# A change to a kernel

A Trainium2 kernel in raw Bass. Each change is traced through the code before it is run; then its result is given, and at the end why.

## The inputs

The reference program's inputs, by name, type and shape:

~~~text
x: float32 [384, 1024]
src: int32 [6528]
dst: int32 [6528]
edge_type_5: int32 [6528]
L0_gnn_edge_type_weights: float32 [4]
L0_gnn_wq: float32 [1024, 1024]
L0_gnn_bq: float32 [1024]
L0_gnn_wk: float32 [1024, 1024]
L0_gnn_bk: float32 [1024]
L0_gnn_wv: float32 [1024, 1024]
L0_gnn_bv: float32 [1024]
L0_gnn_wiq: float32 [1024, 1024]
L0_gnn_biq: float32 [1024]
L0_gnn_wik: float32 [1024, 1024]
L0_gnn_bik: float32 [1024]
L0_gnn_wiv: float32 [1024, 1024]
L0_gnn_biv: float32 [1024]
L0_gnn_wo: float32 [1024, 1024]
L0_gnn_bo: float32 [1024]
L0_ffn_clip_x: float32 [1]
L0_ffn_clip_down: float32 [1]
L0_ffn_w_gate: float32 [352, 1024]
L0_ffn_w_up: float32 [352, 1024]
L0_ffn_w_down: float32 [1024, 352]
~~~

## The kernel

This version passes the check below. Parts that the changes do not touch are left out, as marked.

~~~python
from contextlib import ExitStack
import concourse.bass as bass
from concourse import mybir
F32 = mybir.dt.float32
F32R = mybir.dt.float32r
BF16 = mybir.dt.bfloat16
F16 = mybir.dt.float16
I32 = mybir.dt.int32
I8 = mybir.dt.int8
ALU = mybir.AluOpType
ACT = mybir.ActivationFunctionType
X_AXIS = mybir.AxisListType.X
AXES = (X_AXIS, mybir.AxisListType.XY)
P = 128
N = 384
NT = N // P
C = 1024
KT = C // P
D = 64
HC = C // 2
E = 6528
EC = 56
GROUPS = 13
LISTS = 3
PER_LIST = E // P // LISTS
I_F = 352
I_TILES = [(0, P), (P, P), (2 * P, I_F - 2 * P)]
IT = len(I_TILES)
RING = 4
STAGE = 4
PIECES = [slice(q * C // 4, (q + 1) * C // 4) for q in range(4)]
CV, CIV, CQ, CK, CPAIR, CO = 0, 8, 16, 24, 32, 48
CHUNKS = 56
BACK = 31
AHEAD = 2
TURNED_BACK = (4, 5, 6, 7)
MAGIC = 1.5 * 2.0 ** 23
HALF = 1536.0
HALF_BITS = 0x6600
NO_EDGE = -1e30
LEAST_WEIGHT = 1e-30
QMAX = 127.0
LN_EPS = 1e-5
ROOT_C = 32.0
SCALE = 1.0 / D ** 0.5
BIAS_V, BIAS_Q, BIAS_K, BIAS_IQ, BIAS_IK, BIAS_IV = (KT * i for i in range(6))
def gnn_ffn(nc, x, weights, biases, bias_o, edge_cols, edge_rows, edge_w, clips,
            w_gate_up, w_down, codes, out):
    with ExitStack() as ctx:
        def sb(name, shape, dt):
            return ctx.enter_context(nc.sbuf_tensor(name, shape, dt))
        def sem(name):
            return ctx.enter_context(nc.semaphore(name))
        X = sb("X", [P, NT, C], F32)
        XT = [sb(f"XT{i}", [P, KT, N], F32R) for i in range(2)]
        AT = [sb(f"AT{i}", [P, KT, N], F32R) for i in range(2)]
        QT = [sb(f"QT{i}", [P, KT, N], F32R) for i in range(2)]
        V2 = sb("V2", [P, NT, C], F32)
        stage = sb("stage", [P, STAGE, C], F32)
        ring = [sb(f"ring{i}", [P, RING, C], F32R) for i in range(2)]
        scratch = sb("scratch", [P, 3 * NT * N], F32)
        PT = [[sb(f"PT{h}{i}", [P, NT, N], F32R) for i in range(2)] for h in range(2)]
        Q2 = [[sb(f"Q2{b}{i}", [P, N], F32R) for i in range(2)] for b in range(2)]
        K2 = [sb(f"K2{i}", [P, N], F32R) for i in range(2)]
        ROWS = [slice(h * D, h * D + D) for h in range(2)]
        VA = [sb(f"VA{h}", [P, NT, P], F32R) for h in range(2)]
        guT = sb("guT", [P, KT, 2 * I_F], BF16)
        wdN = sb("wdN", [P, KT, I_F], BF16)
        ident = sb("ident", [P, P], F32)
        wide = sb("wide", [P, 5 * P], BF16)
        tri = sb("tri", [P, P], BF16)
        place = sb("place", [P, EC], I32)
        last_stats = sb("last_stats", [P, 3, 6], F32)
        bounds = sb("bounds", [P, 4], F32)
        bias = sb("bias", [P, 6 * KT], F32)
        edges = sb("edges", [P, 3, EC], I32)
        erow = sb("erow", [2 * EC, P], I32)
        rows = sb("rows", [2 * EC, P], F16)
        sel = sb("sel", [2 * EC, EC], F16)
        later = sb("later", [P, 8, P], BF16)
        turner = sb("turner", [P, P], F16)
        minus = sb("minus", [P, 1], F32)
        eps = sb("eps", [P, 1], F32)
        unclip = sb("unclip", [P, 1], F32)
        scaled_inv = sb("scaled_inv", [P, NT], F32)
        fsc = sb("fsc", [P, 3, 2 * 4, 2], F32)
        ecol = sb("ecol", [P, 8, EC], F32)
        dup = sb("dup", [P, EC], F32)
        diag = sb("diag", [P, P], F32)
        ew = sb("ew", [P, 8, 4], F32)
        clip = sb("clip", [P, 4, 2], F32)
        stats = sb("stats", [P, NT, 2, 6], F32)
        mv = sb("mv", [P, NT, 2], F32)
        rs = sb("rs", [P, 7, NT], F32)
        sums = sb("sums", [P, 3], F32)
# ... lines 96 to 101 left out
        PS = ctx.enter_context(nc.psum_tensor("PS", [P, 8, HC], F32))
        PROJ, TPOSE, OUT = 0, 2, 1
        def score_bank(p, h, m):
            return 2 + h * NT + m if p < 7 else 2 + (2 * m + h) % 4
        def turn_bank(p, h, m):
            return 2 + h * NT + m if p < 7 else 2 + (h * NT + m) % 4
        INNER_V = ((7, 6, 5), (0, 1, 4))
        KEYS = 4
# ... lines 110 to 113 left out
        FFN_BUF = (2, 0, 1, 2, 0, 1, 0, 1)
        FFN_LANDED = (32, 32, 32, 48, 64, 64, 96, 80)
        SM = [scratch[:, h * NT * N:(h + 1) * NT * N].rearrange("p (t n) -> p t n", t=NT) for h in range(2)]
        mask = scratch[:, 2 * NT * N:3 * NT * N].rearrange("p (t n) -> p t n", t=NT)
        bo_bc = scratch[:, C + I_F:2 * C + I_F]
        at = KT * N // 2
# ... lines 120 to 130 left out
        row_part = [V2[:, m, 0:HC] for m in range(NT)]
        blank = scratch[:, 3 * C:3 * C + N].rearrange("p (a n) -> p a n", a=1)
        tables = [scratch[:, 0:NT * N], scratch[:, NT * N:2 * NT * N],
                  PT[0][0][:, :, :].rearrange("p t n -> p (t n)").bitcast(F32)]
        mask_flat = scratch[:, 2 * NT * N:3 * NT * N]
        gu_ps = PS[:, 2, :].bitcast(F16).rearrange("p (k i) -> p k i", k=KT)
        DN_BANK = (6, 2, 0)
        wdT = stage[:, 2:4, :].rearrange("p s c -> p (s c)").bitcast(BF16)[:, 0:IT * C].rearrange("p (i c) -> p i c", i=IT)
        def dn_ps(i):
            return PS[:, DN_BANK[i], :].bitcast(BF16)
        WO, GATE, UP, DOWN, RED = ((0, 6), (7, 4), (5, (2, 4))), (2, 5, 1), (0, 7, 3), ((6, 2, 3, 4), (0, 5, 1, 7)), (5, 4)
        DIRECT, SPREAD = (5, 1, 7), 2
        ROW_PIECES = (slice(0, HC // 2), slice(HC // 2, HC))
        TURNED = ((1, 0, 7), (3, 6, 4))
        V_BANK = (7, 6, 0, 1, 0, 1, 0, 1)
        FIRST = (4, 5, 6, 0, 1, 2, 3, 7)
        def x_turned(k):
            return PS[:, k, 0:N].rearrange("p (m n) -> p m n", m=NT) if k < 7 else PS[:, 4:4 + NT, N:HC]
        xt_tile = [[XT[i][:, k, :].rearrange("p (m n) -> p m n", m=NT) for k in range(KT)] for i in range(2)]
        def wo_chunk(c):
            if c < RING:
                return [ring[i][:, c, :] for i in range(2)]
            area, at_c = (QT, (c - RING) * C) if c < 7 else (AT, 0)
            return [area[i][:, :, :].rearrange("p k n -> p (k n)")[:, at_c:at_c + C] for i in range(2)]
        def turned(hf, m):
            return PS[:, TURNED[hf][m], :].rearrange("p (k n) -> p k n", k=4)
        stage_in = [sem(f"stage_in{i}") for i in range(STAGE)]
        w_high = sem("w_high")
        w_low = sem("w_low")
        w_used = sem("w_used")
        x_in = [sem(f"x_in{i}") for i in range(NT)]
        edges_in = sem("edges_in")
        small_in = sem("small_in")
        bc_in = sem("bc_in")
        bo_added = sem("bo_added")
        consts = sem("consts")
        dve_chain = sem("dve_chain")
        act_chain = sem("act_chain")
        sums_in = sem("sums_in")
        var_ready = sem("var_ready")
        root_ready = sem("root_ready")
        y_ready = sem("y_ready")
        t_full = sem("t_full")
        t_high = sem("t_high")
        t_low = sem("t_low")
        proj_high = sem("proj_high")
        proj_low = sem("proj_low")
        acc_free = sem("acc_free")
        rows_ready = sem("rows_ready")
        cols_ready = sem("cols_ready")
        blank_ready = sem("blank_ready")
        kind_ready = sem("kind_ready")
        codes_blank = [sem(f"codes_blank{b}") for b in range(LISTS)]
        place_ready = sem("place_ready")
        scattered = [sem(f"scattered{b}") for b in range(LISTS)]
        code_back = [sem(f"code_back{b}") for b in range(LISTS)]
        pool_chain = sem("pool_chain")
        key_full = sem("key_full")
        key_used = sem("key_used")
        ffn_in = [sem(f"ffn_in{i}") for i in range(3)]
        iv_full = sem("iv_full")
# ... lines 192 to 240 left out
        class Chain:
            def __init__(self, eng, s):
                self.eng, self.sem, self.n = eng, s, 0
            def link(self, ins):
                ins.then_inc(self.sem, 1)
                self.n = self.n + 1
            def join(self):
                self.eng.wait_ge(self.sem, self.n)
            def step(self, ins):
                self.link(ins)
                self.join()
        block = ctx.enter_context(nc.Block())
        @block.sync
        def _(sp):
            def load(c, slot):
                sp.dma_start(stage[:, slot, :], weights[bass.ds(c, 1), :, :].rearrange("c p n -> p (c n)")
                             ).then_inc(stage_in[slot], 16)
            def load_ffn(s, taken):
                if taken:
                    sp.wait_ge(ffn_evac, taken)
                i, j = s // 4, s % 4
                buf = FFN_BUF[s]
                if j < IT:
                    sp.dma_start(gu_in[buf], w_gate_up[IT * i + j:IT * i + j + 1, :, :].rearrange(
                        "s p (b n) -> p (s b) n", b=2)).then_inc(ffn_in[buf], 16)
                sp.dma_start(dn_in[buf], w_down[s:s + 1, :, :].rearrange("s p n -> p (s n)")
                             ).then_inc(ffn_in[buf], 16)
            for t in range(NT):
                sp.dma_start(X[:, t, :], x[t * P:(t + 1) * P, :]).then_inc(x_in[t], 16)
            for c in range(STAGE):
                load(c, c)
            sp.wait_ge(blank_ready, 1)
            for b in range(LISTS):
                sp.dma_start(codes[b].rearrange("(m p n) -> p m n", m=NT, p=P), blank.to_broadcast([P, NT, N])
                             ).then_inc(codes_blank[b], 16)
            def chunks(first, last):
                with sp.Fori(first // STAGE, last // STAGE) as i:
                    for j in range(STAGE):
                        sp.wait_ge(w_low, STAGE * i + (j - STAGE + 1))
                        load(STAGE * i + j, j)
            def next_chunk(c):
                sp.wait_ge(w_low, c - STAGE + 1)
                load(c, c % STAGE)
# ... lines 284 to 311 left out
        def _(pool):
# ... lines 313 to 332 left out
            pool.affine_select(out=turner[:, :], in_=turner[:, :], compare_op=ALU.not_equal, fill=1.0,
                               base=0, pattern=[[-1, P]], channel_multiplier=1).then_inc(consts, 1)
            pool.memset(blank, 0.0).then_inc(blank_ready, 1)
            chain = Chain(pool, pool_chain)
            chain.step(pool.affine_select(out=sel[:, :], in_=sel[:, :], compare_op=ALU.not_equal, fill=float(N),
                                          base=0, pattern=[[-1, EC]], channel_multiplier=1))
            pool.affine_select(out=sel[:, :], in_=sel[:, :], compare_op=ALU.not_equal, fill=1.0,
                               base=-EC, pattern=[[-1, EC]], channel_multiplier=1).then_inc(rows_ready, 1)
            SRC, DST, KEY, TYP, NEG, VAL, SPARE = range(7)
# ... lines 342 to 344 left out
            chain.link(pool.tensor_copy(ecol[:, DST, :], edges[:, 1, :]))
            chain.step(pool.tensor_scalar(ecol[:, TYP, :], edges[:, 2, :], 4.0, -1.0, ALU.min, ALU.add))
            chain.link(pool.tensor_scalar(ecol[:, KEY, :], ecol[:, SRC, :], float(N), None, ALU.mult))
            chain.step(pool.tensor_scalar(ecol[:, NEG, :], ecol[:, TYP, :], 0.0, 4.0, ALU.is_lt, ALU.mult))
            chain.link(pool.tensor_tensor(ecol[:, KEY, :], ecol[:, KEY, :], ecol[:, DST, :], ALU.add))
            chain.step(pool.tensor_tensor(ecol[:, TYP, :], ecol[:, TYP, :], ecol[:, NEG, :], ALU.add))
            pool.sem_inc(cols_ready, 1)
            def edge_values():
                parts = (VAL, NEG, SPARE, SPARE + 1)
                pool.wait_ge(kind_ready, 1)
                for w, to in enumerate(parts):
                    chain.link(pool.tensor_scalar(ecol[:, to, :], ecol[:, TYP, :], float(w), ew[:, 5, w:w + 1],
                                                  ALU.is_equal, ALU.mult))
                chain.join()
                chain.link(pool.tensor_tensor(ecol[:, VAL, :], ecol[:, VAL, :], ecol[:, NEG, :], ALU.add))
                chain.step(pool.tensor_tensor(ecol[:, SPARE, :], ecol[:, SPARE, :], ecol[:, SPARE + 1, :], ALU.add))
                chain.step(pool.tensor_tensor(ecol[:, VAL, :], ecol[:, VAL, :], ecol[:, SPARE, :], ALU.add))
            def low(c, slot):
                pool.wait_ge(w_high, c + 1)
                for piece in PIECES:
                    ins = pool.tensor_tensor(ring[1][:, slot, piece], stage[:, slot % STAGE, piece],
                                             ring[0][:, slot, piece].bitcast(F32), ALU.subtract)
                ins.then_inc(w_low, 1)
            pool.wait_ge(y_ready, NT + 1)
            for c in range(CIV + 1):
                low(c, c % RING)
            edge_values()
            low(CIV + 1, (CIV + 1) % RING)
            pool.wait_ge(place_ready, 1)
            for i in range(PER_LIST):
                for b in range(LISTS):
                    t = b * PER_LIST + i
                    if i:
                        pool.wait_ge(scattered[b], 16 * i)
                    else:
                        pool.wait_ge(codes_blank[b], 16)
                    pool.indirect_dma_start(codes[b].rearrange("(n a) -> n a", a=1),
                                            bass.IndirectOffsetOnAxis(ap=place[:, t:t + 1], axis=0),
                                            ecol[:, VAL, t:t + 1], None, bounds_check=N * N - 1, oob_is_err=False
# ... lines 384 to 394 left out
            def spare_low(c):
                pool.wait_ge(w_high, c + 1)
                high, low_part = wo_chunk(c - CO)
                pool.tensor_tensor(low_part, stage[:, c % STAGE, :], high.bitcast(F32), ALU.subtract).then_inc(w_low, 1)
            def pair_v(u):
                for h, r in enumerate(ROWS):
                    if u:
                        pool.wait_ge(o_full, 2 * u + h - 1)
                    pool.tensor_copy(VA[h][:, :, r], V2[:, :, u * P + h * D:u * P + h * D + D]).then_inc(vp_high, 1)
                    pool.wait_ge(vp_high, 2 * u + h + 1)
                    pool.sem_inc(vp_seen, 1)
                    pool.tensor_tensor(VA[h][:, :, ROWS[1 - h]], V2[:, :, u * P + h * D:u * P + h * D + D],
                                       VA[h][:, :, r].bitcast(F32), ALU.subtract).then_inc(vp_low, 1)
            pair_v(0)
            for c in range(CPAIR + 4, 40):
# ... lines 410 to 421 left out
            for m in range(NT):
                pool.wait_ge(row_scaled, m + 1)
                for cs in ROW_PIECES:
                    pool.tensor_tensor(X[:, m, cs], row_part[m][:, cs], X[:, m, cs], ALU.add).then_inc(row_out, 1)
        @block.scalar
        def _(act):
            chain = Chain(act, act_chain)
            act.dma_start(edges[:, :, :], edge_cols).then_inc(edges_in, 16)
            act.dma_start(erow[:, :], edge_rows).then_inc(edges_in, 16)
            act.dma_start(bias[:, :], biases).then_inc(small_in, 16)
            act.dma_start(ew[:, 0, :], edge_w.rearrange("(a n) -> a n", a=1).to_broadcast([P, 4])
                          ).then_inc(small_in, 16)
# ... lines 434 to 437 left out
            def high(c2, c, slot):
                act.wait_ge(stage_in[slot % STAGE], 16 * (c2 + 1))
                act.wait_ge(w_used, c + 1)
                act.activation(ring[0][:, slot, :], stage[:, slot % STAGE, :], ACT.Copy).then_inc(w_high, 1)
            def spare_high(c):
                act.wait_ge(stage_in[c % STAGE], 16 * (c // STAGE + 1))
                act.wait_ge(w_used, RING + (CO if c == CHUNKS - 1 else CO - 1))
                act.activation(wo_chunk(c - CO)[0], stage[:, c % STAGE, :], ACT.Copy).then_inc(w_high, 1)
            def t_take(tau, bank, dst):
                act.wait_ge(t_full, tau + 1)
                act.activation(dst, PS[:, bank, 0:N], ACT.Copy).then_inc(t_high, 1)
            def root(var, m):
                act.activation(rs[:, 1, m:m + 1], var, ACT.Sqrt, scale=0.25, bias=eps[:, 0:1]).then_inc(root_ready, 1)
            act.wait_ge(var_ready, 1)
            root(mv[:, 0, 1:2], 0)
# ... lines 453 to 469 left out
            def early(dst, chunk0, bias0):
                with act.Fori(0, 2) as i:
                    for j in range(4):
                        high(i + ((chunk0 + AHEAD + j) // STAGE), 4 * i + (chunk0 + AHEAD + j), (j + AHEAD) % RING)
                        act.wait_ge(w_used, 4 * i + (RING + chunk0 + j + 1))
                        act.activation(dst[0][:, bass.ds(4 * i + j, 1), :].rearrange("p k n -> p (k n)"),
                                       PS[:, PROJ + j % 2, 0:N], ACT.Identity,
                                       bias=bias[:, bass.ds(4 * i + (bias0 + j), 1)]).then_inc(proj_high, 1)
            act.wait_ge(small_in, 3 * 16)
            def ffn_take(s):
                i, j = s // 4, s % 4
                act.wait_ge(ffn_q, s + 1)
                act.activation(wdN[:, s, :], dn_half[FFN_BUF[s]], ACT.Identity, bias=minus[:, 0:1]).then_inc(down_packed, 1)
                if j < IT:
                    i0, iw = I_TILES[j]
                    act.wait_ge(ffn_full, IT * i + j + 1)
                    act.activation(guT[:, :, I_F * i + i0:I_F * i + i0 + iw], gu_ps[:, :, 0:iw], ACT.Identity,
                                   bias=minus[:, 0:1]).then_inc(ffn_evac, 1)
            for s in range(8):
                high((s + AHEAD) // STAGE, s + AHEAD, (s + AHEAD) % RING)
                if s == 1:
                    chain.step(act.activation(ew[:, 1, :], ew[:, 0, :], ACT.Abs))
                    chain.step(act.activation(ew[:, 2, :], ew[:, 1, :], ACT.Exp, scale=-1.0))
                elif s == 2:
                    act.activation(ew[:, 3, :], ew[:, 2, :], ACT.Ln, bias=1.0).then_inc(soft_in, 1)
                elif s == 3:
                    act.activation(clip[:, 1, :], clip[:, 0, :], ACT.Exp, scale=-1.0).then_inc(soft_in, 1)
                elif s == 7:
                    ffn_take(0)
                act.wait_ge(w_used, RING + s + 1)
                act.activation(AT[0][:, s, :], PS[:, V_BANK[s], 0:N], ACT.Identity,
                               bias=bias[:, BIAS_V + s:BIAS_V + s + 1]).then_inc(proj_high, 1)
            for s in range(8):
                high((s + CIV + AHEAD) // STAGE, s + CIV + AHEAD, (s + AHEAD) % RING)
# ... lines 504 to 508 left out
                    for m in range(NT):
                        if m < NT - 1:
                            act.wait_ge(iv_full, 2 * (s // 4) + m + 1)
                        else:
                            act.wait_ge(w_used, RING + CIV + s + 1)
                        act.activation(V2[:, m, s // 4 * HC:(s // 4 + 1) * HC], PS[:, INNER_V[s // 4][m], :], ACT.Copy
                                       ).then_inc(acc_free, 1)
            early(QT, CQ, BIAS_Q)
            early(AT, CK, BIAS_K)
            def q_high(t):
                act.wait_ge(w_used, 2 * t + (RING + CPAIR + 1))
                act.activation(Q2[t % 2][0][:, :], PS[:, PROJ, 0:N], ACT.Identity,
                               bias=bias[:, BIAS_IQ + t:BIAS_IQ + t + 1]).then_inc(proj_high, 1)
            def k_high(t):
                act.wait_ge(w_used, 2 * t + (RING + CPAIR + 2))
                act.activation(K2[0][:, :], PS[:, PROJ + (t < 2), 0:N], ACT.Identity,
                               bias=bias[:, BIAS_IK + t:BIAS_IK + t + 1]).then_inc(proj_high, 1)
            def exps(p, h):
                act.wait_ge(greatest_in, 2 * p + h + 1)
                for m in range(NT):
                    ins = act.activation(SM[h][:, m, :], SM[h][:, m, :], ACT.Exp, scale=-1.0,
                                         bias=smx[:, 0, h * NT + m:h * NT + m + 1],
                                         accum_out=smx[:, 2, h * NT + m:h * NT + m + 1])
                ins.then_inc(exp_done, 1)
            def o_take(u, h):
                r = slice(h * D, h * D + D)
                act.wait_ge(o_full, 2 * u + h + 1)
                act.activation(XT[0][r, u, :], PS[r, OUT, 0:N], ACT.Identity,
                               bias=bias[r, BIAS_IV + u:BIAS_IV + u + 1]).then_inc(o_high, 1)
            def probs_high(u, h):
                for m in range(NT):
                    t_take(6 * u + (KT + h * NT + m), turn_bank(u, h, m), PT[h][0][:, m, :])
            def pair_high(c):
                high(c // STAGE, c, c % RING)
# ... lines 543 to 591 left out
            for m in range(NT):
# ... lines 593 to 597 left out
                if m < NT - 1:
                    act.wait_ge(mean_ready, m + 1)
                    act.activation(V2[:, m, :], X[:, m, :], ACT.Identity, bias=nmean[:, m:m + 1]).then_inc(centred, 1)
                    act.wait_ge(centred, m + 1)
                    act.wait_ge(inv_ready, m + 1)
# ... lines 603 to 619 left out
            def down_take(i):
                iw = I_TILES[i][1]
                act.wait_ge(down_full, i + 1)
                act.activation(wdT[0:iw, i, :], dn_ps(i)[0:iw, :], ACT.Copy).then_inc(down_ready, 1)
# ... lines 624 to 639 left out
        def _(pe):
            pe.sem_inc(w_used, RING)
            pe.wait_ge(consts, 11)
            def keep_clock(n, columns=slice(0, N), bank=0):
                for _ in range(n):
                    pe.matmul(PS[:, bank, columns], wide[:, 0:P], wide[:, 0:columns.stop - columns.start],
                              start=True, stop=True)
# ... lines 647 to 658 left out
            def passes(outs, lhs, rhs, start, stop):
                for n, (a, b) in enumerate(((0, 0), (0, 1), (1, 0))):
                    ins = pe.matmul(outs, lhs[a], rhs[b], start=start and n == 0, stop=stop and n == 2,
                                    skip_group_check=True)
                return ins
            def begin(c, a):
                pe.wait_ge(w_low, c + 1)
                if a is not None:
                    pe.wait_ge(proj_low, a + 1)
            def part(slot, bank, src, ks):
                w = [ring[i][:, slot, :].rearrange("p (k o) -> p k o", k=KT) for i in range(2)]
                for k in ks:
                    ins = passes(PS[:, PROJ + bank, 0:N], [w[i][:, k, :] for i in range(2)],
                                 [src[i][:, k, :] for i in range(2)], k == 0, k == KT - 1)
                return ins
            def finish(ins):
                ins.then_inc(w_used, 1)
            def project(c, a, slot, src):
                begin(c, a)
                finish(part(slot, slot % 2, src, range(KT)))
            def ffn_turn(s):
                if s % 4 == IT:
                    return
                n = IT * (s // 4) + s % 4
                pe.wait_ge(ffn_q, s + 1)
                if n:
                    pe.wait_ge(ffn_evac, n)
                buf, iw = FFN_BUF[s], I_TILES[s % 4][1]
                for k in range(KT):
                    ins = pe.transpose(gu_ps[:, k, 0:iw], gu_half[buf][0:iw, k // 4, k % 4 * P:(k % 4 + 1) * P],
                                       turner[0:iw, 0:iw])
                ins.then_inc(ffn_full, 1)
            def keys(g):
                if g > 1:
                    pe.wait_ge(key_used, g - 1)
                for n in range(4):
                    e = 4 * g + n
                    ins = pe.matmul(PS[:, KEYS + g % 2, n * P:(n + 1) * P],
                                    sel[:, e:e + 1].to_broadcast([2 * EC, P]), rows[:, :], start=True, stop=True,
                                    skip_group_check=True)
                ins.then_inc(key_full, 1)
# ... lines 700 to 703 left out
                def rest(n):
                    k = FIRST[n]
                    if s == 0:
                        pe.wait_ge(t_low, 2 + n + 1)
                    pe.matmul(outs, w[0][:, k, :], XT[1][:, k, :], start=False, stop=False, skip_group_check=True)
                def low_weight(n):
                    k = FIRST[n]
                    return pe.matmul(outs, w[1][:, k, :], XT[0][:, k, :], start=False, stop=n == KT - 1,
                                     skip_group_check=True)
# ... lines 713 to 740 left out
            for c in range(8):
                i, j = c // 4, c % 4
                pe.wait_ge(w_low, CIV + c + 1)
                if i == 0:
                    pe.wait_ge(proj_low, 2 * j + 4)
                w = [ring[s][:, c % RING, :].rearrange("p (k o) -> p k o", k=2) for s in range(2)]
                for m in range(NT):
                    if c == 0 and m == 2:
                        pe.wait_ge(key_used, 13)
                    if c == 4 and m == 0:
                        pe.wait_ge(proj_low, 8 + 2)
                    for k2 in range(2):
                        k = 2 * j + k2
# ... lines 754 to 756 left out
                        ins.then_inc(iv_full, 1)
                finish(ins)
                if c < 6:
                    ffn_turn(c + 2)
            pe.wait_ge(acc_free, NT + 1)
            project(CQ, 8, 0, XT)
            pe.wait_ge(acc_free, 2 * NT)
            for c in range(CQ + 1, CK):
                project(c, c - CQ + 8, c % RING, XT)
            with pe.Fori(0, 2) as i:
                for j in range(4):
                    project(4 * i + (CK + j), 4 * i + (16 + j), j, XT)
            def score(p, tiles):
                for m in tiles:
                    for n, (a, b) in enumerate(((0, 0), (0, 1), (1, 0))):
                        for h, r in enumerate(ROWS):
                            ins = pe.matmul(PS[:, score_bank(p, h, m), 0:N], Q2[p % 2][a][r, m * P:(m + 1) * P],
                                            K2[b][r, :], start=n == 0, stop=n == 2)
                            if n == 2:
                                ins.then_inc(s_full[h], 1)
            def turn_probs(u, h):
                pe.wait_ge(p_ready, 2 * u + h + 1)
                for m in range(NT):
                    if u == 7 and (h, m) > (1, 0):
                        pe.wait_ge(t_low, 2 + KT + 6 * u + m)
                    for n in range(NT):
                        ins = pe.transpose(PS[:, turn_bank(u, h, m), n * P:(n + 1) * P],
                                           SM[h][:, n, m * P:(m + 1) * P], ident[:, :])
                    ins.then_inc(t_full, 1)
            def weigh(u, h):
                pe.wait_ge(vp_low, 2 * u + h + 1)
                if u or h:
                    pe.wait_ge(o_low, 2 * u + h)
                pe.wait_ge(t_low, 2 + KT + 6 * u + NT * (h + 1))
                for m in range(NT):
                    for s in range(2):
                        ins = pe.matmul(PS[:, OUT, 0:N], VA[h][:, m, :], PT[h][s][:, m, :],
                                        start=(m, s) == (0, 0), stop=(m, s) == (NT - 1, 1))
                ins.then_inc(o_full, 1)
            def pair_part(c, ks, bank=0):
                return part(c % RING, bank, QT if c % 2 == 0 else AT, ks)
            def pair_project(c, bank=0):
                finish(pair_part(c, range(KT), bank))
            project(32, 24, 0, QT)
            project(33, 25, 1, AT)
            begin(34, 26)
            pair_part(34, range(0, 6))
            pe.wait_ge(proj_low, 2 + 26)
            score(0, range(NT))
            finish(pair_part(34, range(6, 8)))
            begin(35, 27)
            pair_project(35, 1)
            turn_probs(0, 0)
            turn_probs(0, 1)
            begin(36, 28)
            pair_project(36)
            pe.wait_ge(proj_low, 2 + 28)
            weigh(0, 0)
            for u in range(5):
                pe.wait_ge(proj_low, 2 + 2 * u + 28)
                pe.wait_ge(t_low, 2 + KT + 6 * u + 6)
                score(u + 1, range(NT))
                begin(37 + 2 * u, 2 * u + 30)
# ... lines 820 to 826 left out
            def output(m, hf, js):
                for j in js:
                    w = [chunk[:, :].rearrange("p (k o) -> p k o", k=2) for chunk in wo_chunk(4 * hf + j)]
                    if m == 0 or (m, hf) == (1, 0):
                        pe.wait_ge(w_low, CO + 4 * hf + j + 1)
                        pe.wait_ge(o_low, 4 * (j + 1))
                    for k2 in range(2):
                        k = 2 * j + k2
                        ins = passes(PS[:, WO[m][hf], :], [XT[i][:, k, m * P:(m + 1) * P] for i in range(2)],
                                     [w[i][:, k2, :] for i in range(2)], k == 0, k == KT - 1)
                    if j == 3:
                        ins.then_inc(wo_full, 1)
            pe.wait_ge(proj_low, 2 + 38)
            pe.wait_ge(t_low, 2 + KT + 6 * 6)
            score(6, range(NT))
# ... lines 842 to 845 left out
            turn_probs(6, 1)
            pe.wait_ge(proj_low, 2 + 40)
            output(0, 0, (0, 1))
            weigh(6, 0)
# ... lines 850 to 870 left out
            def output_last(g):
                if g:
                    pe.wait_ge(x_added, 4)
                cs = slice(g * HC // 2, (g + 1) * HC // 2)
                for j in range(4):
                    w = [chunk[:, :].rearrange("p (k o) -> p k o", k=2) for chunk in wo_chunk(4 + j)]
                    for k2 in range(2):
                        k = 2 * j + k2
                        ins = passes(PS[:, WO[2][1][g], cs], [XT[i][:, k, 2 * P:3 * P] for i in range(2)],
                                     [w[i][:, k2, cs] for i in range(2)], k == 0, k == KT - 1)
                ins.then_inc(wo_full, 1)
            def turn_y(m, hf):
                pe.wait_ge(y_scaled, m + 1 if m < NT - 1 else NT + hf)
                for k in range(4):
                    kc = 4 * hf + k
                    ins = pe.transpose(turned(hf, m)[:, k, :], V2[:, m, kc * P:(kc + 1) * P], ident[:, :])
                ins.then_inc(yt_full, 1)
            def spread_max(n, at_col, turns):
                pe.wait_ge(red_t, turns)
                pe.transpose(PS[:, RED[n], 0:P], gmx[:, at_col:at_col + 1].to_broadcast([P, P]), ident[:, :]
                             ).then_inc(red_b, 1)
# ... lines 892 to 909 left out
            def gate_up(g, i, ks, ms=slice(0, N)):
                i0, iw = I_TILES[i]
                for k in ks:
                    ins = pe.matmul(PS[0:iw, (GATE, UP)[g][i], ms], guT[:, k, g * I_F + i0:g * I_F + i0 + iw],
                                    xqT[:, k, ms], start=(k == 0 and ms.start == 0), stop=(k == KT - 1 and ms.stop == N),
                                    skip_group_check=True)
                return ins
# ... lines 917 to 957 left out
            def down_in(i):
                pe.wait_ge(down_ready, max(i + 1, 2))
                pe.wait_ge(hq_ready, i + 1)
            def direct(m, i):
                iw = I_TILES[i][1]
                ins = pe.matmul(PS[:, DIRECT[m], :], hq[0:iw, i, m * P:(m + 1) * P], wdT[0:iw, i, 0:HC],
                                start=(i == 0), stop=(i == IT - 1), skip_group_check=True)
                if i == IT - 1:
                    ins.then_inc(row_full, 1)
            def down(n):
                j = TURNED_BACK[n]
                for i, (_, iw) in enumerate(I_TILES):
                    ins = pe.matmul(PS[:, DOWN[0][n], 0:N], wdT[0:iw, i, j * P:(j + 1) * P], hq[0:iw, i, :],
                                    start=(i == 0), stop=(i == IT - 1), skip_group_check=True)
                ins.then_inc(d_full, 1)
            def turn_back(n):
                pe.wait_ge(d_scaled, n + 1)
                if n:
                    pe.wait_ge(row_scaled, n)
                for m in range(NT):
                    ins = pe.transpose(PS[:, DOWN[1][n], m * P:(m + 1) * P], down_t[n][:, m * P:(m + 1) * P], ident[:, :])
                ins.then_inc(back_full, 1)
# ... lines 980 to 991 left out
        def _(dve):
# ... lines 993 to 995 left out
            def root_first(var, m):
                chain.link(dve.tensor_scalar(rs[:, 0, m:m + 1], var, LN_EPS, 0.25, ALU.add, ALU.mult))
            def root_turn(n, m):
                dve.wait_ge(root_ready, n)
                chain.link(dve.reciprocal(rs[:, 4, m:m + 1], rs[:, 1, m:m + 1]))
            def root_next(m):
                chain.link(dve.scalar_tensor_tensor(rs[:, 3, m:m + 1], rs[:, 4, m:m + 1], rs[:, 0, m:m + 1],
                                                    rs[:, 1, m:m + 1], ALU.mult, ALU.add))
            def root_last(m):
                chain.link(dve.reciprocal(rs[:, 2, m:m + 1], rs[:, 3, m:m + 1]))
            def norm(m, cs=slice(0, C)):
                dve.tensor_scalar(V2[:, m, cs], X[:, m, cs], mv[:, m, 0:1], rs[:, 2, m:m + 1],
                                  ALU.subtract, ALU.mult).then_inc(y_ready, 1)
            dve.wait_ge(x_in[0], 16)
            for g in range(2):
# ... lines 1011 to 1046 left out
            def t_rest(tau, bank, high, low):
                dve.wait_ge(t_high, tau + 1)
                dve.tensor_tensor(low, PS[:, bank, 0:N], high.bitcast(F32), ALU.subtract).then_inc(t_low, 1)
            for n, k in enumerate(FIRST):
                dve.wait_ge(t_high, n + 1)
                dve.tensor_tensor(xt_tile[1][k], x_turned(k), xt_tile[0][k].bitcast(F32), ALU.subtract).then_inc(t_low, 1)
            SRC, DST, KEY, TYP, NEG, VAL = range(6)
            def tile_low(a, k, b, dst, col):
                dve.wait_ge(proj_high, a + 1)
                at_k = [dst[s][:, bass.ds(k, 1), :].rearrange("p k n -> p (k n)") for s in range(2)]
                dve.scalar_tensor_tensor(at_k[1], PS[:, PROJ + b, 0:N], bias[:, bass.ds(col, 1)],
                                         at_k[0].bitcast(F32), ALU.add, ALU.subtract).then_inc(proj_low, 1)
            dve.wait_ge(small_in, 3 * 16)
            def once(g):
                if g > 1:
                    dve.wait_ge(key_used, g - 1)
                dve.wait_ge(key_full, g + 1)
                for n in range(4):
                    e = 4 * g + n
                    ins = dve.scalar_tensor_tensor(later[:, g % 2 * 4 + n, :], PS[:, KEYS + g % 2, n * P:(n + 1) * P],
                                                   ecol[:, KEY, e:e + 1], tri[:, :], ALU.is_equal, ALU.mult,
                                                   accum_out=dup[:, e:e + 1])
                ins.then_inc(key_used, 1)
# ... lines 1070 to 1086 left out
            def low(c):
                dve.wait_ge(w_high, c + 1)
                dve.tensor_tensor(ring[1][:, c % RING, :], stage[:, c % STAGE, :], ring[0][:, c % RING, :].bitcast(F32),
                                  ALU.subtract).then_inc(w_low, 1)
            def kind_weights():
                dve.wait_ge(soft_in, 1)
                chain.step(dve.scalar_tensor_tensor(ew[:, 4, :], ew[:, 0, :], 0.0, ew[:, 3, :], ALU.max, ALU.add))
                dve.tensor_scalar(ew[:, 5, :], ew[:, 4, :], 1.0 / SCALE, LEAST_WEIGHT, ALU.mult, ALU.max
                                  ).then_inc(kind_ready, 1)
            for s in range(8):
# ... lines 1097 to 1100 left out
                if s == 6:
                    dve.wait_ge(key_used, GROUPS)
                    used = slice(0, LISTS * PER_LIST)
                    dve.scalar_tensor_tensor(place[:, used], dup[:, used], 2.0 ** 20, ecol[:, KEY, used], ALU.mult, ALU.add
                                             ).then_inc(place_ready, 1)
                if s == 5:
# ... lines 1107 to 1116 left out
            for s in range(8):
                low(CQ + 2 + s)
                if s < 2 * NT:
                    m, cs = s // 2, slice(s % 2 * HC, (s % 2 + 1) * HC)
                    dve.tensor_tensor(X[:, m, cs], X[:, m, cs], bo_bc[:, cs], ALU.add).then_inc(bo_added, 1)
                tile_low(s + 8, s, s % 2, QT, s + BIAS_Q)
            dve.wait_ge(soft_in, 2)
            chain.step(dve.tensor_scalar(clip[:, 2, :], clip[:, 1, :], 1.0, None, ALU.add))
            chain.step(dve.tensor_scalar(unclip[:, :], clip[:, 2, 0:1], QMAX, None, ALU.mult))
            chain.step(dve.reciprocal(clip[:, 3, :], clip[:, 2, :]))
            chain.step(dve.tensor_scalar(clip[:, 2, :], clip[:, 3, :], 1.0 / QMAX, None, ALU.mult))
            def k_tile(s):
                if CK + 2 + s < BACK:
                    low(CK + 2 + s)
                tile_low(s + 16, s, s % 2, AT, s + BIAS_K)
            def edge_base():
                for b in range(LISTS):
                    dve.wait_ge(codes_blank[b], 16)
                dve.wait_ge(kind_ready, 1)
                chain.link(dve.tensor_scalar(diag[:, :], ident[:, :], 0.0, NO_EDGE, ALU.is_equal, ALU.mult))
                chain.step(dve.memset(mask_flat, NO_EDGE))
                for m in range(NT):
                    chain.link(dve.scalar_tensor_tensor(mask[:, m, m * P:(m + 1) * P], ident[:, :], ew[:, 5, 3:4],
                                                        diag[:, :], ALU.mult, ALU.add))
                chain.join()
            def edges_over(b):
                dve.wait_ge(code_back[b], 16)
                chain.step(dve.copy_predicated(mask_flat, tables[b].bitcast(I32), tables[b]))
            for s in range(7):
                k_tile(s)
                if s == 1:
                    edge_base()
            edges_over(0)
            k_tile(7)
            edges_over(1)
            def q_low(t):
                dve.wait_ge(proj_high, 2 * t + 25)
                dve.scalar_tensor_tensor(Q2[t % 2][1][:, :], PS[:, PROJ, 0:N], bias[:, BIAS_IQ + t:BIAS_IQ + t + 1],
                                         Q2[t % 2][0][:, :].bitcast(F32), ALU.add, ALU.subtract).then_inc(proj_low, 1)
            def k_low(t):
                dve.wait_ge(proj_high, 2 * t + 26)
                dve.scalar_tensor_tensor(K2[1][:, :], PS[:, PROJ + (t < 2), 0:N], bias[:, BIAS_IK + t:BIAS_IK + t + 1],
                                         K2[0][:, :].bitcast(F32), ALU.add, ALU.subtract).then_inc(proj_low, 1)
            def masked(p, h, tiles):
                for m in tiles:
                    dve.wait_ge(s_full[h], NT * p + m + 1)
                    dve.sem_inc(s_seen, 1)
                    ins = dve.tensor_tensor_reduce(SM[h][:, m, :], PS[:, score_bank(p, h, m), 0:N], mask[:, m, :],
                                                   -SCALE, 3e38, ALU.add, ALU.min,
                                                   smx[:, 0, h * NT + m:h * NT + m + 1])
                    if (p, m) == (7, 0):
                        ins.then_inc(s_free, 1)
                    if m == NT - 1:
                        ins.then_inc(greatest_in, 1)
            def normalise(p, h):
                hs = slice(h * NT, (h + 1) * NT)
                dve.wait_ge(exp_done, 2 * p + h + 1)
                chain.step(dve.reciprocal(smx[:, 3, hs], smx[:, 2, hs]))
                for m in range(NT):
                    ins = dve.tensor_scalar(SM[h][:, m, :], SM[h][:, m, :], smx[:, 3, h * NT + m:h * NT + m + 1],
                                            None, ALU.mult)
                ins.then_inc(p_ready, 1)
            def o_rest(u, h):
                r = ROWS[h]
                dve.wait_ge(o_high, 2 * u + h + 1)
                chain.step(dve.scalar_tensor_tensor(XT[1][r, u, :], PS[r, OUT, 0:N], bias[r, BIAS_IV + u:BIAS_IV + u + 1],
                                                    XT[0][r, u, :].bitcast(F32), ALU.add, ALU.subtract))
                dve.tensor_tensor(XT[1][r, u, :], PS[ROWS[1 - h], OUT, 0:N], XT[1][r, u, :].bitcast(F32), ALU.add
                                  ).then_inc(o_low, 1)
            def probs_low(u, h):
                for m in range(NT):
                    t_rest(6 * u + (KT + h * NT + m), turn_bank(u, h, m), PT[h][0][:, m, :], PT[h][1][:, m, :])
# ... lines 1189 to 1224 left out
            def greatest(n):
                dve.wait_ge(red_b, n + 1)
                chain.step(dve.tensor_reduce(gmx[:, 9 + n:10 + n], PS[:, RED[n], 0:P], X_AXIS, ALU.max))
                return dve.reciprocal(gmx[:, 11 + n:12 + n], gmx[:, 9 + n:10 + n])
            most, least, over, under = (smx[:, c, :] for c in range(4))
            for m in range(NT):
# ... lines 1231 to 1238 left out
                for n, cs, acc in parts:
# ... lines 1240 to 1244 left out
                    dve.tensor_tensor_reduce(X[:, m, cs], acc, X[:, m, cs], 1.0, -3e38,
                                             ALU.add, ALU.max, to).then_inc(x_added, 1)
                    dve.wait_ge(x_added, t + 1)
                    chain.link(dve.bn_stats(last_stats[:, n, :] if m == NT - 1 else stats[:, m, n, :], X[:, m, cs]))
# ... lines 1249 to 1286 left out
            def last_y(hf):
                cs = slice(hf * HC, (hf + 1) * HC)
                dve.tensor_scalar(V2[:, NT - 1, cs], X[:, NT - 1, cs], mv[:, NT - 1, 0:1], scaled_inv[:, NT - 1:NT],
                                  ALU.subtract, ALU.mult).then_inc(y_scaled, 1)
            dve.wait_ge(inv_ready, NT)
            dve.wait_ge(y_scaled, NT - 1)
# ... lines 1293 to 1295 left out
            def widen(src, dst):
                return dve.tensor_copy(dst, src)
# ... lines 1298 to 1336 left out
            for n, j in enumerate(TURNED_BACK):
                cs = slice(j * P, (j + 1) * P)
                dve.wait_ge(back_full, n + 1)
                dve.tensor_tensor(X[:, :, cs], PS[:, DOWN[1][n], 0:N].rearrange("p (m n) -> p m n", m=NT), X[:, :, cs],
                                  ALU.add).then_inc(y_out, 1)
NAMES = ["x", "weights", "biases", "bias_o", "edge_cols", "edge_rows", "edge_w", "clips",
         "w_gate_up", "w_down"]
# ... lines 1344 to 1347 left out
    def tiles(w):
        return np.asarray(w).reshape(KT, P, KT, P).transpose(0, 3, 2, 1).reshape(KT, P, C)
    def halves(w):
        return np.asarray(w).reshape(2, HC, 4, 2, P).transpose(0, 2, 4, 3, 1).reshape(8, P, C)
# ... lines 1352 to 1370 left out
def kernel(**inputs):
# ... lines 1372 to 1376 left out
    args = [nc.dram_tensor(f"in_{n}", arrays[f"in_{n}"].shape, mybir.dt.from_np(arrays[f"in_{n}"].dtype),
                           kind="ExternalInput").ap() for n in NAMES]
    out = nc.dram_tensor("out", (N, C), F32, kind="ExternalOutput").ap()
    codes = [nc.dram_tensor(f"codes{b}", (N * N,), F32, kind="Internal").ap() for b in range(LISTS)]
# ... lines 1381 to 1384 left out
~~~

## The check

Each version is built for the chip and then run in the instruction-level simulator with its race detector on. The run must end, and the outputs must be finite and agree with the reference within bounds. A version can fail by a data race, a semaphore race, a deadlock, NaN or inf, wrong values, a read of memory that it has not written, or a refusal by the build. The simulator fills memory that was never written with NaN and refuses most reads of bytes that still belong to an earlier tile.

## Change 1, to the kernel above

~~~diff
--- before.py
+++ after.py
@@ -61,7 +61,7 @@
         scratch = sb("scratch", [P, 3 * NT * N], F32)
         PT = [[sb(f"PT{h}{i}", [P, NT, N], F32R) for i in range(2)] for h in range(2)]
         Q2 = [[sb(f"Q2{b}{i}", [P, N], F32R) for i in range(2)] for b in range(2)]
-        K2 = [sb(f"K2{i}", [P, N], F32R) for i in range(2)]
+        K2 = [[sb(f"K2{h}{i}", [P, N], F32R) for i in range(2)] for h in range(2)]
         ROWS = [slice(h * D, h * D + D) for h in range(2)]
         VA = [sb(f"VA{h}", [P, NT, P], F32R) for h in range(2)]
         guT = sb("guT", [P, KT, 2 * I_F], BF16)
@@ -77,7 +77,7 @@
         erow = sb("erow", [2 * EC, P], I32)
         rows = sb("rows", [2 * EC, P], F16)
         sel = sb("sel", [2 * EC, EC], F16)
-        later = sb("later", [P, 8, P], BF16)
+        later = wdN[:, 4:8, :].rearrange("p a b -> p (a b)")[:, 0:8 * P].rearrange("p (n q) -> p n q", n=8)
         turner = sb("turner", [P, P], F16)
         minus = sb("minus", [P, 1], F32)
         eps = sb("eps", [P, 1], F32)
@@ -173,6 +173,7 @@
         t_full = sem("t_full")
         t_high = sem("t_high")
         t_low = sem("t_low")
+        beside_zero = sem("beside_zero")
         proj_high = sem("proj_high")
         proj_low = sem("proj_low")
         acc_free = sem("acc_free")
@@ -365,6 +366,12 @@
                     ins = pool.tensor_tensor(ring[1][:, slot, piece], stage[:, slot % STAGE, piece],
                                              ring[0][:, slot, piece].bitcast(F32), ALU.subtract)
                 ins.then_inc(w_low, 1)
+            pool.wait_ge(blank_ready, 1)
+            for h in range(2):
+                for i in range(2):
+                    r = ROWS[1 - h]
+                    chain.step(pool.tensor_copy(K2[h][i][r, :], blank[r, 0, :]))
+            pool.sem_inc(beside_zero, 1)
             pool.wait_ge(y_ready, NT + 1)
             for c in range(CIV + 1):
                 low(c, c % RING)
@@ -521,8 +528,10 @@
                                bias=bias[:, BIAS_IQ + t:BIAS_IQ + t + 1]).then_inc(proj_high, 1)
             def k_high(t):
                 act.wait_ge(w_used, 2 * t + (RING + CPAIR + 2))
-                act.activation(K2[0][:, :], PS[:, PROJ + (t < 2), 0:N], ACT.Identity,
-                               bias=bias[:, BIAS_IK + t:BIAS_IK + t + 1]).then_inc(proj_high, 1)
+                for h, r in enumerate(ROWS):
+                    ins = act.activation(K2[h][0][r, :], PS[r, PROJ + (t < 2), 0:N], ACT.Identity,
+                                         bias=bias[r, BIAS_IK + t:BIAS_IK + t + 1])
+                ins.then_inc(proj_high, 1)
             def exps(p, h):
                 act.wait_ge(greatest_in, 2 * p + h + 1)
                 for m in range(NT):
@@ -769,9 +778,9 @@
             def score(p, tiles):
                 for m in tiles:
                     for n, (a, b) in enumerate(((0, 0), (0, 1), (1, 0))):
-                        for h, r in enumerate(ROWS):
-                            ins = pe.matmul(PS[:, score_bank(p, h, m), 0:N], Q2[p % 2][a][r, m * P:(m + 1) * P],
-                                            K2[b][r, :], start=n == 0, stop=n == 2)
+                        for h in range(2):
+                            ins = pe.matmul(PS[:, score_bank(p, h, m), 0:N], Q2[p % 2][a][:, m * P:(m + 1) * P],
+                                            K2[h][b][:, :], start=n == 0, stop=n == 2)
                             if n == 2:
                                 ins.then_inc(s_full[h], 1)
             def turn_probs(u, h):
@@ -801,6 +810,7 @@
             project(33, 25, 1, AT)
             begin(34, 26)
             pair_part(34, range(0, 6))
+            pe.wait_ge(beside_zero, 1)
             pe.wait_ge(proj_low, 2 + 26)
             score(0, range(NT))
             finish(pair_part(34, range(6, 8)))
@@ -1155,8 +1165,11 @@
                                          Q2[t % 2][0][:, :].bitcast(F32), ALU.add, ALU.subtract).then_inc(proj_low, 1)
             def k_low(t):
                 dve.wait_ge(proj_high, 2 * t + 26)
-                dve.scalar_tensor_tensor(K2[1][:, :], PS[:, PROJ + (t < 2), 0:N], bias[:, BIAS_IK + t:BIAS_IK + t + 1],
-                                         K2[0][:, :].bitcast(F32), ALU.add, ALU.subtract).then_inc(proj_low, 1)
+                for h, r in enumerate(ROWS):
+                    ins = dve.scalar_tensor_tensor(K2[h][1][r, :], PS[r, PROJ + (t < 2), 0:N],
+                                                   bias[r, BIAS_IK + t:BIAS_IK + t + 1],
+                                                   K2[h][0][r, :].bitcast(F32), ALU.add, ALU.subtract)
+                ins.then_inc(proj_low, 1)
             def masked(p, h, tiles):
                 for m in tiles:
                     dve.wait_ge(s_full[h], NT * p + m + 1)
~~~

### Trace

1. Hunks in order.
- `K2` becomes four `[P, N]` F32R tiles `K2[h][i]` instead of two.
- `later` becomes a view of `wdN[:, 4:8, :]` instead of its own tensor.
- New semaphore `beside_zero`.
- Pool waits on `blank_ready`, copies `blank[r, 0, :]` into `K2[h][i][ROWS[1 - h]]` four times, then increments `beside_zero`.
- `k_high` splits into two activations, one per head.
- `score` contracts over 128 partitions, reading `K2[h][b][:, :]`.
- PE waits on `beside_zero` before `score(0, ...)`.
- `k_low` splits into two instructions, one per head.

2. Space, per partition. Added: 2 × 384 × 4 = 3072 bytes. Removed: `later`, 8 × 128 × 2 = 2048 bytes. Net +1024.
- X 12288, XT 24576, AT 24576, QT 24576, V2 12288, stage 16384, ring 32768, scratch 13824, PT 18432, Q2 6144, K2 6144, VA 3072, guT 11264, wdN 5632: 211968.
- ident 512, wide 1280, tri 256, place 224, last_stats 72, bounds 16, bias 192, edges 672, erow 512, rows 256, sel 112, turner 256, minus, eps and unclip 12, scaled_inv 12, fsc 192, ecol 1792, dup 224, diag 512, ew 128, clip 32, stats 144, mv 24, rs 84, sums 12: 7528.
- Printed total 219496. The passing version had 218472.
- The Trainium skill, "SBUF — State Buffer", gives 224 KiB (229376) active, and about 208 KiB (212992) if the descriptor scratch is reserved. The passing version already exceeds 212992, so that figure is not this kernel's limit.
- Against 229376 the margin is 9880 bytes, less lines 96 to 101, which are left out. The printed lines show no overflow, but the true limit cannot be fixed from them.

3. The view `later`. `wdN[:, 4:8, :]` is 4 × 352 = 1408 contiguous BF16 elements per partition. The first 1024 are taken, in bounds. Slot q covers elements 128q to 128q + 127. `wdN[:, 4]` is elements 0–351 (slots 0–2), `wdN[:, 5]` is 352–703 (slots 2–5), and `wdN[:, 6]` is 704–1055 (slots 5–7).

4. Who touches these bytes? DVE `once(g)` writes `later[:, g % 2 * 4 + n, :]` for g = 0..12. g = 11 writes slots 4–7 and g = 12 writes slots 0–3. Each call ends in `ins.then_inc(key_used, 1)`, so 13 marks the last. ACT `ffn_take(s)` writes `wdN[:, s, :]` after `act.wait_ge(ffn_q, s + 1)`. No printed line reads `later`. The suspicion: can `ffn_take(4..6)` overlap `once(11)` or `once(12)`, as a write-write race or as corruption of the down weights?

5. The ordering chain for step 4.
- DVE executes `dve.wait_ge(key_used, GROUPS)` at `s == 6` of its first loop, so every `once` is complete by then.
- PE executes `pe.wait_ge(key_used, 13)` at `c == 0 and m == 2`, before `finish(ins)` of chunk CIV. That increment brings `w_used` to RING + 9 = 13.
- `ffn_take(0)` runs at `s == 7` of ACT's first loop, just before `act.wait_ge(w_used, RING + s + 1)` with value 12. It writes `wdN[:, 0]`, outside the view.
- In ACT's second loop `high` takes c = s + 10 and waits for `w_used >= s + 11`. At s = 2 that is 13, so everything ACT issues after that wait follows `key_used` = 13.
- `ffn_take(4)` also has a gate of its own. `ffn_take(2)` waits for `ffn_full >= 3`. `ffn_turn(2)` has n = 2 and provides the third increment. PE issues it as `ffn_turn(c + 2)` at c = 0, after its `key_used` wait.
- `ffn_full` has PE as its only printed incrementer, one per turn. So `ffn_take(2)` passes its wait only after `once(12)` completes.
- The calls for s = 1..7 and `ffn_step` are left out. `ffn_turn(4)` needs `ffn_evac >= 3`, and `ffn_take(4)` waits for `ffn_full >= 4`, which only that turn supplies. `ffn_take(2)` therefore precedes `ffn_take(4)` on ACT's queue.
- The `wdN[:, 4]` write is ordered after the last `later` write through `key_used` and `ffn_full`. s = 5 and 6 follow by the same counts.

6. The zero fill. `pool.memset(blank, 0.0).then_inc(blank_ready, 1)` writes all 128 partitions, and `pool.wait_ge(blank_ready, 1)` puts completion ahead of the reads. SP also waits for 1. The semaphore has a single increment, so both waits are unambiguous.
- h = 0 fills partitions 64–127 and h = 1 fills 0–63. Both shapes are [64, 384], and source and destination share their partitions.
- Both operands are SBUF, F32 into F32R, the pairing Pool uses in `pool.tensor_copy(VA[h][:, :, r], V2[...])`. This is a compute copy, not a casting DMA.
- Each copy is a `chain.step`, so `pool.sem_inc(beside_zero, 1)` fires after all four complete. Later chain waits use `self.n` and shift by 4 automatically.

7. Can `blank` be overwritten during the copies? It is `scratch[:, 3072:3456]`, inside `mask_flat` (2304:3456).
- `dve.memset(mask_flat, NO_EDGE)` follows `dve.wait_ge(kind_ready, 1)` and `low(CK + 2 + s)`, whose `w_high` wait depends on chunks passing through the ring.
- PE cannot finish chunk 0 without `w_low >= 1`. Pool's `low(0, 0)` supplies that, and it is issued after the four joined copies. DVE's earlier `proj_high` waits carry this order.
- `bo_bc` is 1376:2400 and `SM` ends at 2304, so neither overlaps `blank`.

8. Deadlock. The new Pool block waits only on Pool's own instructions. PE's `beside_zero` wait has one increment, made long before chunk 34.

9. `k_high` and `k_low` counts.
- Each still increments once per call, so `dve.wait_ge(proj_high, 2 * t + 26)` gives 26 at t = 0, 32 at t = 3 and 40 at t = 7, unchanged.
- The increment sits on h = 1, while the consumer needs h = 0 too. The Trainium skill, "PSUM — Partial Sum Buffer", states that the ScalarE and VectorE queues are strict FIFO, but it states completion order only for matmuls.
- The kernel's `exps` and `normalise` signal on the last of three in the same way. The two halves here are equal in size and touch disjoint partitions. This is a small residual risk rather than a shown fault.
- ACT and DVE read the same bank, `PROJ + (t < 2)`, separated by `proj_high`.
- Each DVE instruction has `bias[r]` and `K2[h][0][r]` starting on the same partition, 0 or 64.

10. Writes to the K tiles. Pool writes `ROWS[1 - h]`, while ACT and DVE write `ROWS[h]`. The partitions are disjoint, and the zeros persist through all eight pairs. Before `score(0)`, `beside_zero` covers the zero half and `proj_low >= 28` covers the other, so every byte read is written.

11. Values of `score`. The sum over 128 partitions of `Q2 × K2[h][b]` has zeros on the other head's 64 rows.
- `q_high` and `q_low` write `Q2[...][:, :]` in full with finite values, so no NaN is multiplied by 0.
- The result equals the former 64-row product.
- Banks at p = 0 are 2–4 and 5–7. At p = 7, m = 0 uses 2 and 3, and m = 2 uses `2 + 4 % 4` = 2 and 3. All are unchanged.
- The two groups open at once sit in different banks, each with its own `start`. The `s_full[h]` increments are unchanged.

12. Weighing. No certain fault appears. The riskiest new access is ACT's write of `wdN[:, 4, :]` over `later`. It is closed by `pe.wait_ge(key_used, 13)`, carried to ACT by `act.wait_ge(ffn_full, IT * i + j + 1)`. Residual risks are the extra 1024 bytes against an unconfirmed limit, and the signalling on the last of two instructions. The forecast is a pass.

Verdict before the run: it passes the check (chance of passing: 80 in 100).

### Result

The version passed the check. It also gave the right result on a Trainium2 chip.

## Why change 1 passed

A near version failed with a data race:

~~~text
RaceCondition: Serialization hazard (Pool instruction with Q7 core 0 reading SBUF partitions 64-79 then Pool instruction with Q7 core 4 reading SBUF partitions 64-79): the earlier instruction is Pool instruction #35 and engine Pool is only synchronized with Pool instructions through #33 when the current instruction issues; two Q7 cores both reading, or both writing, the same 16 SBUF partitions at the same time can corrupt data and hang the Pool engine (seen on trn2 hardware). Make the Pool engine wait for the earlier instruction's completion before it issues the current one.
Earlier instruction:
[cut]
~~~

From that version to this one:

~~~diff
--- before.py
+++ after.py
@@ -371,6 +371,6 @@
                 for i in range(2):
                     r = ROWS[1 - h]
-                    ins = pool.tensor_copy(K2[h][i][r, :], blank[r, 0, :])
-            ins.then_inc(beside_zero, 1)
+                    chain.step(pool.tensor_copy(K2[h][i][r, :], blank[r, 0, :]))
+            pool.sem_inc(beside_zero, 1)
             pool.wait_ge(y_ready, NT + 1)
             for c in range(CIV + 1):
~~~

The weakest place is the four new Pool copies out of `blank`. For h = 0, `r = ROWS[1 - h]` is partitions 64–127, so those copies start at partition 64.

The deciding rule comes from the message: two Q7 cores may not both read the same 16 partitions at once. The Trainium skill, "GPSIMD Engine Reference", says consecutive Pool instructions are no barrier between cores.

The near version ended with `ins.then_inc(beside_zero, 1)`, and only PE waits on that semaphore. Pool therefore went on with the copies unjoined. #35 is likely the second h = 0 copy, with #33 the last joined instruction before the four. The later instruction is cut from the message. It is likely the first 128-partition `tensor_tensor` of `low(0, 0)`, because the h = 1 copies read only partitions 0–63.

`chain.step(pool.tensor_copy(K2[h][i][r, :], blank[r, 0, :]))` makes Pool wait for each copy to complete. This keeps the copies apart from `low` and makes the bare `pool.sem_inc(beside_zero, 1)` follow landed zeros. The near version on a chip: not run.

The trace in hindsight. Step 6 quoted the deciding line, `chain.step`, but credited it only with ordering `beside_zero`. It never raised the Q7 core hazard, and step 12 ranked `wdN[:, 4, :]` riskiest instead.

Step 5 is loose in "`ffn_take(4)` also has a gate of its own". Within that call the `wdN` write comes after `act.wait_ge(ffn_q, s + 1)` alone; the call's `ffn_full` wait comes later. The guard that the step goes on to show is `ffn_take(2)`'s wait for `ffn_full >= 3`.

The byte sums hold: 211968 + 7528 = 219496. Steps 2, 5 and 7 leaned on left-out lines. The result settles the extra 1024 bytes. The race detector accepted step 9's signalling on the last instruction.

To carry over. When a change adds Pool instructions that start at a partition other than 0, check that Pool itself waits for completion between them and any other Pool instruction in which a different Q7 core reads 16 partitions that they read, or writes 16 partitions that they write. A semaphore that only another engine waits on does not by itself hold Pool back.
